# A change to a kernel

A Trainium2 kernel in raw Bass. Each change is traced through the code before it is run; then its result is given, and at the end why.

## The inputs

From the reference program:

~~~python
kernel_name = 'mk_metaformer_d4_conv_nchw256_r4_b13ede'
~~~

The reference program's inputs, by name, type and shape:

~~~text
x: float32 [4, 64, 16, 16]
L0_conv_fc_w: float32 [64, 64]
L0_conv_fc_b: float32 [64]
L0_conv_dist_w: float32 [16, 64]
L0_conv_bn_gamma: float32 [64]
L0_conv_bn_beta: float32 [64]
L0_ffn_router_w: float32 [8, 64]
L0_ffn_w1: float32 [8, 682, 64]
L0_ffn_w2: float32 [8, 64, 682]
L0_ffn_w3: float32 [8, 682, 64]
L1_conv_Wq: float32 [64, 64]
L1_conv_Wk: float32 [16, 64]
L1_conv_Wv: float32 [16, 64]
L1_conv_gamma_q: float32 [64]
L1_conv_beta_q: float32 [64]
L1_conv_gamma_v: float32 [16]
L1_conv_beta_v: float32 [16]
L1_conv_pos_w: float32 [16, 1, 7, 7]
L1_conv_pos_b: float32 [16]
L1_ffn_Wr: float32 [64, 8]
L1_ffn_br: float32 [8]
L1_ffn_W1: float32 [8, 64, 128]
L1_ffn_b1: float32 [8, 128]
L1_ffn_W2: float32 [8, 128, 64]
L1_ffn_b2: float32 [8, 64]
L1_ffn_gamma: float32 [64]
L1_ffn_beta: float32 [64]
L2_conv_w_qkv: float32 [384, 64, 3, 3]
L2_conv_head_scale: float32 [8]
L2_conv_w_out: float32 [64, 128, 1, 1]
L2_conv_gamma: float32 [64]
L2_conv_beta: float32 [64]
L2_ffn_gate_w: float32 [64, 8]
L2_ffn_gate_b: float32 [8]
L2_ffn_w1: float32 [8, 64, 256]
L2_ffn_b1: float32 [8, 256]
L2_ffn_w2: float32 [8, 256, 64]
L2_ffn_b2: float32 [8, 64]
L3_conv_w_l: float32 [32, 64, 3, 3]
L3_conv_s_l: float32 [32]
L3_conv_o_l: float32 [32]
L3_conv_w_r: float32 [32, 64, 3, 3]
L3_conv_s_r: float32 [32]
L3_conv_o_r: float32 [32]
L3_conv_w_t: float32 [32, 64, 3, 3]
L3_conv_s_t: float32 [32]
L3_conv_o_t: float32 [32]
L3_conv_w_b: float32 [32, 64, 3, 3]
L3_conv_s_b: float32 [32]
L3_conv_o_b: float32 [32]
L3_conv_w2: float32 [64, 32, 3, 3]
L3_conv_s2: float32 [64]
L3_conv_o2: float32 [64]
L3_conv_w1: float32 [64, 64, 1, 1]
L3_conv_s1: float32 [64]
L3_conv_o1: float32 [64]
L3_ffn_W_gat: float32 [64, 16]
L3_ffn_att_src: float32 [4, 4]
L3_ffn_att_dst: float32 [4, 4]
L3_ffn_b_gat: float32 [16]
L3_ffn_ln_gamma: float32 [16]
L3_ffn_ln_beta: float32 [16]
L3_ffn_W1: float32 [4, 64, 128]
L3_ffn_b1: float32 [4, 128]
L3_ffn_W2: float32 [4, 128, 64]
L3_ffn_b2: float32 [4, 64]
L3_ffn_edge_index: int32 [2, 262144]
~~~

## The kernel

This version passes the check below. Parts that the changes do not touch are left out, as marked.

~~~python
from contextlib import ExitStack
import numpy as np
import concourse.bass as bass
from concourse import mybir
F32 = mybir.dt.float32
F32R = mybir.dt.float32r
F16 = mybir.dt.float16
I32 = mybir.dt.int32
ALU = mybir.AluOpType
ACT = mybir.ActivationFunctionType
AX = mybir.AxisListType
P = 128
C = 64
B, HH, WW = 4, 16, 16
N = HH * WW
T = B * N
NB = T // P
HALF = 512
BIG = 1.0e30
class Chain:
    def __init__(self, sem):
        self.sem, self.n, self.base = sem, 0, 0
    def __call__(self, eng, ins):
        ins.then_inc(self.sem, 1)
        self.n += 1
        eng.wait_ge(self.sem, self.n + self.base)
    def go_on(self, ins):
        ins.then_inc(self.sem, 1)
# ... lines 29 to 31 left out
class Shared:
    def __init__(self, nc, ctx):
        self.nc, self.ctx, self.sems, self.norms, self.backs, self.pads = nc, ctx, {}, 0, 0, 0
        self.dve_step = Chain(self.sem("dve_step"))
        self.act_step = Chain(self.sem("act_step"))
        sb = lambda name, shape: ctx.enter_context(nc.sbuf_tensor(name, shape, F32))
        self.X = sb("X", [P, NB, C])
# ... lines 39 to 42 left out
        self.XT = sb("XT", [C + 1, T])
        self.Y = sb("Y", [C, T])
        self.Y2 = sb("Y2", [P, HALF])
        self.ident = sb("ident", [P, P])
        self.PS = ctx.enter_context(nc.psum_tensor("PS", [P, 8, HALF], F32))
    def sem(self, name):
        if name not in self.sems:
# ... lines 50 to 56 stand in the diff
def over(ap, shape):
    return ap.unsqueeze(2).broadcast_to(shape)
def norm_vector(v, m, eps):
    k = m.norms + 1
    do = lambda ins: m.dve_step(v, ins)
    var, dev, rdev = (m.stat[:, j, :] for j in range(1, 4))
    full = [P, NB, C]
    for j in range(NB):
        m.dve_step.go_on(v.bn_stats(m.moments[:, j, 0:6], m.X[:, j, :]))
    v.wait_ge(m.dve_step.sem, m.dve_step.n)
    for j in range(NB):
        m.dve_step.go_on(v.bn_aggr(m.moments[:, j, 6:8], m.moments[:, j, 0:6]))
    v.wait_ge(m.dve_step.sem, m.dve_step.n)
    v.tensor_scalar(var.unsqueeze(2), m.moments[:, :, 7:8], eps, None, ALU.add).then_inc(m.sem("norm_var"), 1)
# ... lines 71 to 73 left out
    v.tensor_tensor(m.Xn[:], m.Xn[:], over(rdev, full), ALU.mult).then_inc(m.sem("norm_out"), 1)
    v.wait_ge(m.sem("norm_out"), k)
def norm_scalar(a, m, padded=None):
# ... lines 77 to 79 left out
    for h in range(2):
        a.wait_ge(m.sem("norm_turned"), 2 * (k - 1) + h + 1)
        a.copy(m.XT[0:C, h * HALF:(h + 1) * HALF], m.PS[0:C, h, :]).then_inc(m.sem("norm_xt"), 1)
    if padded is not None:
        a.wait_ge(m.sem("padded_zero"), m.pads + 1)
        for low in range(2):
# ... lines 86 to 92 left out
        last = t.transpose(m.PS[0:C, j // 4, (j % 4) * P:(j % 4 + 1) * P], m.Xn[:, j, :], m.ident[:])
# ... lines 94 to 96 left out
def back_tensor(t, m, stacked=False):
    t.wait_ge(m.sem("y_ready"), m.backs + 1)
    if stacked:
        for j in range(NB // 2):
            last = t.transpose(m.PS[:, 7, j * P:(j + 1) * P], m.Y2[:, j * P:(j + 1) * P], m.ident[:])
    else:
        for j in range(NB):
            last = t.transpose(m.PS[:, 7, j * C:(j + 1) * C], m.Y[:, j * P:(j + 1) * P], m.ident[0:C, 0:C])
    last.then_inc(m.sem("y_turned"), 1)
# ... lines 106 to 110 left out
def back_vector(v, m, stacked=False):
    y, view = turned_result(m, stacked)
    v.wait_ge(m.sem("y_turned"), m.backs + 1)
    m.dve_step(v, v.tensor_tensor(view(m.X), view(m.X), y, ALU.add))
def batch_stats_vector(v, m, rows, src, stats, agg, eps, gamma, beta, scale, shift, tag):
    do = lambda ins: m.dve_step(v, ins)
# ... lines 117 to 129 left out
def softmax_vector(v, m, p, rows, blocks, mx, tag, k):
    do = lambda ins: m.dve_step(v, ins)
    shape = [rows, blocks, 8]
    do(v.tensor_reduce(mx, p, AX.X, ALU.max))
    v.tensor_tensor(p, p, over(mx, shape), ALU.subtract).then_inc(m.sem(tag + "_less_max"), 1)
    v.wait_ge(m.sem(tag + "_exp"), k)
    do(v.tensor_reduce(mx, p, AX.X, ALU.add))
    do(v.reciprocal(mx, mx))
    do(v.tensor_tensor(p, p, over(mx, shape), ALU.mult))
# ... lines 139 to 141 left out
SENTINEL = -1.0e30
def top_mask_vector(v, m, p16, top8, marked, blocks, choices, keep, wide):
    do = lambda ins: m.dve_step(v, ins)
# ... lines 145 to 148 left out
    for b in range(blocks):
        do(v.match_replace(out=marked[:, b, 0:wide + 8 - keep], in_to_replace=top8[:, b, :],
                           in_values=p16[:, b, 0:wide + 8 - keep], imm_value=-2 * BIG))
    do(v.tensor_scalar(marked[:, :, 0:wide], marked[:, :, 0:wide], -1.5 * BIG, None, ALU.is_lt))
def load_stage(nc, m, w):
    with ExitStack() as ctx:
        xc = ctx.enter_context(nc.sbuf_tensor("xc", [C, T], F32))
        loaded = m.sem("loaded")
        block = ctx.enter_context(nc.Block())
        @block.sync
        def _(sp):
            sp.dma_start(m.ident[:], w["ident"]).then_inc(loaded, 16)
            sp.dma_start(xc[:].rearrange("c (b n) -> c b n", b=B), w["x"]).then_inc(loaded, 16)
            sp.dma_start(m.XT[C:C + 1, :], w["ones"]).then_inc(loaded, 16)
            sp.wait_ge(loaded, 48)
        @block.tensor
        def _(t):
            t.wait_ge(loaded, 48)
            for j in range(NB):
                last = t.transpose(m.PS[:, 0, j * C:(j + 1) * C], xc[:, j * P:(j + 1) * P], m.ident[0:C, 0:C])
            last.then_inc(m.sem("x_turned"), 1)
        @block.vector
        def _(v):
            v.wait_ge(m.sem("x_turned"), 1)
            m.dve_step(v, v.tensor_copy(m.X[:], m.PS[:, 0, :].rearrange("p (n c) -> p n c", n=NB)))
def store_stage(nc, m, w, out):
    with ExitStack() as ctx:
        xc = ctx.enter_context(nc.sbuf_tensor("xo", [C, T], F32))
        block = ctx.enter_context(nc.Block())
        @block.tensor
        def _(t):
            for j in range(NB):
                last = t.transpose(m.PS[0:C, j // 4, (j % 4) * P:(j % 4 + 1) * P], m.X[:, j, :], m.ident[:])
            last.then_inc(m.sem("out_turned"), 1)
        @block.vector
        def _(v):
            v.wait_ge(m.sem("out_turned"), 1)
            v.tensor_copy(xc[:].rearrange("c (k f) -> c k f", k=2), m.PS[0:C, 0:2, :]).then_inc(m.sem("out_ready"), 1)
        @block.sync
        def _(sp):
            sp.wait_ge(m.sem("out_ready"), 1)
            sp.dma_start(out, xc[:].rearrange("c (b n) -> c b n", b=B)).then_inc(m.sem("stored"), 16)
            sp.wait_ge(m.sem("stored"), 16)
# ... lines 192 to 198 stand in the diff
        dist_w, fc_w, bn = sb("dist_w", [C, EMB]), sb("fc_w", [C + 1, C]), sb("bn", [C, 2])
        left, right = sb("left", [DIST_ROWS, T]), sb("right", [DIST_ROWS, T])
        near = sb("near", [P, NB, N])
        work = sb("work", [P, NB, N])
        top8 = sb("top8", [P, NB, 3, 8])
        lin = sb("lin", [P, NB, C + 1])
        edge = sb("edge", [P, NB, C + 1])
        incT = sb("incT", [P, NB, N])
        deg = sb("deg", [P, 2, NB])
        mixed = sb("mixed", [P, NB, C])
# ... lines 209 to 214 stand in the diff
            sp.dma_start(dist_w[:], w["l0_dist_w"]).then_inc(S("w"), 16)
# ... lines 216 to 223 stand in the diff
                g.memset(buf[:], 0.0).then_inc(S("minus"), 1)
# ... lines 225 to 230 stand in the diff
            a.wait_ge(S("emb"), 1)
            for h in range(2):
                half = slice(h * HALF, (h + 1) * HALF)
                if h == 0:
                    a.wait_ge(S("minus"), 4)
                a.copy(right[0:EMB, half], m.PS[0:EMB, 2 + h, :]).then_inc(S("rows"), 1)
                a.mul(left[0:EMB, half], m.PS[0:EMB, 2 + h, :], 2.0).then_inc(S("rows"), 1)
                a.activation(left[32:32 + EMB, half], m.PS[0:EMB, 2 + h, :], ACT.Square).then_inc(S("rows"), 1)
                a.activation(right[64:64 + EMB, half], m.PS[0:EMB, 2 + h, :], ACT.Square).then_inc(S("rows"), 1)
            a.wait_ge(S("lin"), 1)
            a.copy(lin[:, :, 0:C], m.PS[:, 6, :].rearrange("p (n c) -> p n c", n=NB)).then_inc(S("lin_sb"), 1)
            for b in range(B):
                a.wait_ge(S("inc_turned"), b + 1)
                a.copy(incT[:, 2 * b:2 * b + 2, :], m.PS[:, 2 + b, :].rearrange("p (a n) -> p a n", a=2)).then_inc(S("incT"), 1)
            batch_stats_scalar(a, m, C, agg, "l0c_bn")
            a.wait_ge(m.sem("l0c_bn_affine"), 1)
            for h in range(2):
                part = slice(h * HALF, (h + 1) * HALF)
                a.activation(lo[:, part], m.PS[0:C, h, :], ACT.Identity, bias=aff[:, 1:2], scale=aff[:, 0:1]).then_inc(S("act"), 1)
                a.activation(sig[:, part], m.PS[0:C, h, :], ACT.Sigmoid, bias=aff[:, 1:2], scale=aff[:, 0:1]).then_inc(S("act"), 1)
# ... lines 251 to 298 left out
        def _(v):
# ... lines 300 to 303 left out
            for b in range(B):
# ... lines 305 to 307 left out
                step = m.dve_step
# ... lines 309 to 320 left out
            for j in range(2):
                for b in range(B):
                    d = work[:, 2 * b + j, j * P:(j + 1) * P]
                    ins = v.tensor_tensor(d, d, m.ident[:], ALU.max)
                    if (j, b) == (1, B - 1):
                        ins.then_inc(S("inc"), 1)
# ... lines 327 to 333 left out
            for h in range(2):
                ins = v.tensor_tensor(edge[:, 4 * h:4 * h + 4, 0:C], edge_ps[:, h, :, 0:C], over(deg[:, 0, 4 * h:4 * h + 4], [P, 4, C]), ALU.mult)
                ins.then_inc(S("edge_sb"), 1) if h else do(ins)
# ... lines 337 to 349 left out
            v.tensor_tensor(m.Y[:], lo[:], sig[:], ALU.mult).then_inc(m.sem("y_ready"), 1)
            back_vector(v, m)
    m.norms += 1
    m.backs += 1
# ... lines 354 to 540 stand in the diff
VG = P // KD
PAD1 = R1 // 2
def l1_conv_stage(nc, m, w):
    with ExitStack() as ctx:
        sb = lambda name, shape, dt=F32: ctx.enter_context(nc.sbuf_tensor("l1c_" + name, shape, dt))
        raw7, raw = sb("raw7", [2 * C, VD]), sb("raw", [2 * C, 7, P])
        hi7, lo7, hi, lo = sb("hi7", [2 * C, VD], F32R), sb("lo7", [2 * C, VD], F32R), sb("hi", [2 * C, 7, P], F32R), sb("lo", [2 * C, 7, P], F32R)
        xs, zeros = sb("xs", [2 * C, T], F32R), sb("zeros", [2 * C, 2])
# ... lines 549 to 551 left out
        pick = sb("pick", [P, HEADS1, 2, C])
# ... lines 553 to 561 left out
        S = lambda name: m.sem("l1c_" + name)
        rows_of = lambda j: VD if j == 0 else P
        bank = lambda j: 2 + 2 * (j % 3)
        block = ctx.enter_context(nc.Block())
        @block.sync
        def _(sp):
            for k in range(2):
                half = slice(k * C, (k + 1) * C)
# ... lines 570 to 592 left out
                g.tensor_tensor(high, whole, nothing.broadcast_to(whole.shape), ALU.add).then_inc(S("hi"), 1)
                g.wait_ge(S("hi"), k + 1)
                g.tensor_tensor(low, whole, high, ALU.subtract).then_inc(S("split"), 1)
# ... lines 596 to 629 left out
        def _(a):
# ... lines 631 to 633 left out
            def take(j):
                a.wait_ge(S("proj"), j + 1)
                a.copy(proj[:, j - 1, :].rearrange("p (k f) -> p k f", k=2), m.PS[:, bank(j):bank(j) + 2, :]).then_inc(S("taken"), 1)
# ... lines 637 to 644 left out
            for b in range(B):
                img = m.PS[0:VD, bank(0) + b // 2, (b % 2) * N:(b % 2 + 1) * N].rearrange("c (h w) -> c h w", h=HH)
                ins = a.activation(vimg[:, b, PAD1:PAD1 + HH, PAD1:PAD1 + WW], img, ACT.Identity, bias=aff7[:, 0, 1:2], scale=aff7[:, 0, 0:1])
# ... lines 648 to 677 left out
            v.tensor_tensor(xs[C:2 * C, :], m.XT[0:C, :], xs[0:C, :], ALU.subtract).then_inc(S("xs"), 1)
# ... lines 679 to 724 left out
            v.tensor_copy(m.Y[:].rearrange("c (k f) -> c k f", k=2), m.PS[0:C, 0:2, :]).then_inc(m.sem("y_ready"), 1)
# ... lines 726 to 730 left out
def l1_ffn_stage(nc, m, w):
    with ExitStack() as ctx:
        sb = lambda name, shape, dt=F32: ctx.enter_context(nc.sbuf_tensor("l1f_" + name, shape, dt))
        wr, br = sb("wr", [C, E1]), sb("br", [B, E1])
        raw, b1 = sb("raw", [2 * C, E1, F1]), sb("b1", [F1, E1])
        hi, lo = sb("hi", [2 * C, E1, F1], F32R), sb("lo", [2 * C, E1, F1], F32R)
        xs = sb("xs", [2 * C, T], F32R)
        zeros, zero = sb("zeros", [2 * C, 2]), sb("zero", [1, HALF])
        w2, b2 = sb("w2", [F1, E1, C]), sb("b2", [E1, C])
# ... lines 740 to 743 left out
        rt, mx = sb("rt", [B, 1, 16]), sb("mx", [B, 1])
        cap, capm = sb("cap", [B, E1]), sb("capm", [B, E1])
        top8, mark = sb("top8", [B, 1, 8]), sb("mark", [B, 1, 16])
        gateT, gateW = sb("gateT", [E1, B]), sb("gateW", [P, B, E1])
        w2g = sb("w2g", [F1, B, E1, C])
        hid = sb("hid", [P, 2 * E1, HALF])
        b2g = sb("b2g", [2 * C, B // 2])
        R = sb("R", [P, NB, C])
        S = lambda name: m.sem("l1f_" + name)
        nw = 8
        steps = [(h, e) for e in range(E1) for h in range(2)]
        block = ctx.enter_context(nc.Block())
        @block.sync
        def _(sp):
            for k in range(2):
                sp.dma_start(raw[k * C:(k + 1) * C, :, :], w["l1_w1"]).then_inc(S("raw"), 16)
            for dst, src in ((wr, "l1_wr"), (br, "l1_br"), (b1, "l1_b1"), (w2, "l1_w2"), (b2, "l1_b2"),
                             (lnw, "l1_ln"), (pickb, "pick4"), (ones, "ones4")):
                sp.dma_start(dst[:], w[src]).then_inc(S("w"), 16)
# ... lines 763 to 771 left out
                g.tensor_tensor(hi[:, part, :], raw[:, part, :], zeros[:, 0:1].unsqueeze(2).broadcast_to(shape), ALU.add).then_inc(S("hi"), 1)
                g.wait_ge(S("hi"), k + 1)
                g.tensor_tensor(lo[:, part, :], raw[:, part, :], hi[:, part, :], ALU.subtract).then_inc(S("split"), 1)
        @block.tensor
        def _(t):
            def up(j):
                h, e = steps[j]
                t.wait_ge(S("split"), e // (E1 // 2) + 1)
                if j >= 2:
                    t.wait_ge(S("hid"), j - 1)
                for part in (hi, lo):
                    last = t.matmul(m.PS[:, 2 + j % 2, :], part[:, e, :], xs[:, h * HALF:(h + 1) * HALF], start=(part is hi), stop=(part is lo))
                last.then_inc(S("up"), 1)
# ... lines 785 to 834 left out
                ins.then_inc(m.sem("y_ready"), 1) if s else m.act_step(a, ins)
# ... lines 836 to 846 left out
            v.tensor_tensor(xs[C:2 * C, :], m.XT[0:C, :], xs[0:C, :], ALU.subtract).then_inc(S("xs"), 1)
# ... lines 848 to 867 left out
            v.tensor_scalar(rt[:, 0, 0:E1], rt[:, 0, 0:E1], mx[:, 0:1], None, ALU.mult).then_inc(S("gate"), 1)
# ... lines 869 to 873 left out
            v.wait_ge(m.sem("y_turned"), m.backs + 1)
# ... lines 875 to 896 left out
PAIRS = [(dy, dx) for dy in (0, 2) for dx in range(3)]
QUAD = 32
def l2_conv_stage(nc, m, w):
    with ExitStack() as ctx:
        sb = lambda name, shape: ctx.enter_context(nc.sbuf_tensor("l2c_" + name, shape, F32))
# ... lines 902 to 922 left out
        S = lambda name: m.sem("l2c_" + name)
        nw = 8
        steps = [(s, g) for s in range(2) for g in range(HEADS2)]
        n = len(steps)
        block = ctx.enter_context(nc.Block())
        @block.sync
        def _(sp):
            for dst, src in ((hs, "l2_hs"), (dis, "dis"), (wqkv, "l2_wqkv"), (parity, "parity"), (head, "head"), (head8, "head8"),
                             (wo, "l2_wo"), (bn, "l2_bn")):
                sp.dma_start(dst[:], w[src]).then_inc(S("w"), 16)
# ... lines 933 to 1048 left out
            a.activation(m.Y[:], m.Y[:], ACT.Relu).then_inc(m.sem("y_ready"), 1)
        @block.gpsimd
        def _(g_):
            g_.memset(xp[:], 0.0).then_inc(m.sem("padded_zero"), 1)
            g_.wait_ge(m.sem("padded_zero"), m.pads + 1)
# ... lines 1054 to 1119 left out
        sb = lambda name, shape, dt=F32: ctx.enter_context(nc.sbuf_tensor("l2f_" + name, shape, dt))
        gw = sb("gw", [C + 1, E2])
        raw, w2, b1, b2 = sb("raw", [2 * C, E2, F2]), sb("w2", [P, E2, 2, C]), sb("b1", [P, E2, 2]), sb("b2", [E2, C])
        hi, lo = sb("hi", [2 * C, E2, F2], F32R), sb("lo", [2 * C, E2, F2], F32R)
        xs = sb("xs", [2 * C, T], F32R)
        zeros = sb("zeros", [2 * C, 2])
        prob, top8, mark = sb("prob", [P, NB, 16]), sb("top8", [P, NB, 8]), sb("mark", [P, NB, 16])
        mx, oh, chosen = sb("mx", [P, NB]), sb("oh", [P, NB, E2]), sb("chosen", [P, NB, E2], I32)
        prb, kept = sb("prb", [P, NB]), sb("kept", [P, NB])
        ohT, one, count = sb("ohT", [E2, T]), sb("one", [E2, T]), sb("count", [E2, T])
        hid = sb("hid", [P, 4, HALF])
        y, flag = sb("y", [P, NB, C]), sb("flag", [P, NB, C], I32)
        fill = sb("fill", [P, 3, NB, C])
        S = lambda name: m.sem("l2f_" + name)
        steps = [(e, h, j) for e in range(E2) for h in range(2) for j in range(2)]
        blocks = lambda bank: m.PS[:, bank, :].rearrange("p (n c) -> p n c", n=NB)
        full = [P, NB, C]
        block = ctx.enter_context(nc.Block())
        @block.sync
        def _(sp):
            for r in range(2):
                sp.dma_start(raw[r * C:(r + 1) * C, :, :], w["l2_w1"]).then_inc(S("raw"), 16)
            for dst, src in ((gw, "l2_gw"), (b1, "l2_b1"), (w2, "l2_w2"), (b2, "l2_b2")):
                sp.dma_start(dst[:], w[src]).then_inc(S("w"), 16)
        @block.gpsimd
        def _(g):
            g.memset(zeros[:], 0.0).then_inc(S("zeros"), 1)
            g.wait_ge(S("zeros"), 1)
            g.wait_ge(S("raw"), 32)
            for e in range(E2):
                g.tensor_tensor(hi[:, e, :], raw[:, e, :], zeros[:, 0:1].broadcast_to([2 * C, F2]), ALU.add).then_inc(S("hi"), 1)
                g.wait_ge(S("hi"), e + 1)
                g.tensor_tensor(lo[:, e, :], raw[:, e, :], hi[:, e, :], ALU.subtract).then_inc(S("split"), 1)
# ... lines 1153 to 1169 left out
            def down(q):
                e, h, j = steps[q]
                if h == 0 and j == 0 and e >= 2:
                    t.wait_ge(S("y"), e - 1)
                t.wait_ge(S("hid"), q + 1)
                for k in range(NB // 2):
                    last = t.matmul(blocks(6 + e % 2)[:, 4 * h + k, :], hid[:, q % 4, k * P:(k + 1) * P], w2[:, e, j, :],
                                    start=(h == 0 and j == 0 and k == 0), stop=(h == 1 and j == 1 and k == NB // 2 - 1), skip_group_check=True)
                last.then_inc(S("down"), 1)
# ... lines 1179 to 1220 left out
            v.tensor_tensor(xs[C:2 * C, :], m.XT[0:C, :], xs[0:C, :], ALU.subtract).then_inc(S("xs"), 1)
# ... lines 1222 to 1260 left out
KB = SEGW // P
# ... lines 1262 to 1269 left out
        sb = lambda name, shape, dt=F32: ctx.enter_context(nc.sbuf_tensor("l3k_" + name, shape, dt))
# ... lines 1271 to 1273 left out
        self.below, self.fill, self.groups = sb("below", [P, SEGS + 1]), sb("fill", [P, SEGS]), sb("groups", [P, GROUPS])
# ... lines 1275 to 1278 left out
    def sem(self, name):
        return self.m.sem("l3k_" + name)
    def load(self, sp, w):
        for j in range(2):
            sp.dma_start(self.edge[:, j, :], w["edges"][j].rearrange("(p n) -> p n", p=P)).then_inc(self.sem("w"), 16)
    def code_vector(self, v):
        S, do, edge, code, key = self.sem, lambda ins: self.m.dve_step(v, ins), self.edge, self.code, self.key
        v.wait_ge(S("w"), 32)
        do(v.tensor_scalar(key[:], edge[:, 1, :], float(T), 1.0, ALU.mult, ALU.add))
        do(v.scalar_tensor_tensor(out=code[:], in0=edge[:, 0, :], scalar=float(T - 1), in1=key[:], op0=ALU.min, op1=ALU.add))
        do(v.tensor_scalar(key[:], code[:], float(SEGS * CODES), None, ALU.is_le))
        do(v.tensor_reduce(self.groups[:], key[:].rearrange("p (g n) -> p g n", g=GROUPS), AX.X, ALU.add))
        v.tensor_reduce(self.most[:, 0:1], self.groups[:], AX.X, ALU.add).then_inc(S("fill"), 1)
        v.tensor_reduce(self.most[:, 1:2], self.groups[:], AX.X, ALU.max).then_inc(S("fill"), 1)
        do(v.memset(self.packed[:], 0.0))
        do(v.scalar_tensor_tensor(out=key[:], in0=code[:], scalar=float(SEGS * CODES), in1=code[:], op0=ALU.is_le, op1=ALU.mult))
# ... lines 1295 to 1306 left out
        t.wait_ge(self.sem("fill"), 2)
# ... lines 1308 to 1310 left out
        S, do, m = self.sem, lambda ins: self.m.dve_step(v, ins), self.m
# ... lines 1312 to 1360 left out
        def _(sp):
            for dst, src in ((w4, "l3_w4"), (w2, "l3_w2"), (w1, "l3_w1"), (so4, "l3_so4"), (so, "l3_so"), (keep, "keep")):
                sp.dma_start(dst[:], w[src]).then_inc(S("w"), 16)
            codes.load(sp, w)
        @block.gpsimd
        def _(g):
            g.memset(xp[:], 0.0).then_inc(m.sem("padded_zero"), 1)
            g.wait_ge(m.sem("padded_zero"), m.pads + 1)
            g.memset(pp[:], 0.0).then_inc(S("pp_zero"), 1)
# ... lines 1370 to 1440 left out
        def _(sp):
            sp.dma_start(iota[:], w["iota"]).then_inc(S("w"), 16)
            for dst, src in ((wg, "l3_wg"), (vecs, "l3_vecs")):
                sp.dma_start(dst[:], w[src]).then_inc(m.sem("l3f_w"), 16)
# ... lines 1445 to 1530 left out
            def take(s):
                a.wait_ge(S("segment"), s + 1)
                for k in range(KB):
                    for h in range(2):
                        a.copy(count[:, KB * s + k, h * HALF:(h + 1) * HALF], m.PS[:, 2 * KB * (s % AGO) + 2 * k + h, :]).then_inc(S("count"), 1)
# ... lines 1536 to 1561 left out
def l3_stage(nc, m, w):
    with ExitStack() as outer:
        count = outer.enter_context(nc.sbuf_tensor("l3_count", [P, NB, T], F32))
# ... lines 1565 to 1574 left out
def l3_attend(nc, m, w, ctx, count, countT, wg, vecs):
# ... lines 1576 to 1609 left out
    def _(sp):
        sp.dma_start(ring[0:16, 0, :], w["pick16"]).then_inc(S("picks"), 16)
        sp.dma_start(ring[0:8, 1, 0:HALF], w["pick8"]).then_inc(S("picks"), 16)
        for dst, src in ((w1[:], w["l3_fw1"]), (b1[:], w["l3_fb1"]), (w2[:], w["l3_fw2"]), (b2[:], w["l3_fb2"].unsqueeze(0))):
            sp.dma_start(dst, src).then_inc(S("experts_w"), 16)
    @block.gpsimd
    def _(g):
        with g.Fori(0, NB // 2) as i:
            for u in range(RING3):
                if u % HEADS3 in POOL_HEADS:
                    g.wait_ge(S("exp"), RING3 * i + (u + 1))
                    g.sem_inc(S("pool_turn"), 1)
                    g.tensor_tensor(ring[:, u, :], ring[:, u, :], counts_of(i, u), ALU.mult).then_inc(S("e_pool"), 1)
# ... lines 1623 to 1689 left out
    def _(a):
# ... lines 1691 to 1713 left out
        def turn(i, u, last=False):
# ... lines 1715 to 1732 left out
    def _(v):
# ... lines 1734 to 1762 left out
        for q in range(8):
            h, f = q // 2, q % 2
            half = slice(f * HALF, (f + 1) * HALF)
# ... lines 1766 to 1785 left out
        def turn(i, u, last=False):
# ... lines 1787 to 1804 left out
        full = [P, NB, HF3]
# ... lines 1806 to 1823 left out
        do(v.tensor_reduce(mx[:], score[:, :, 0:E3], AX.X, ALU.max))
        v.tensor_tensor(score[:, :, 0:E3], score[:, :, 0:E3], over(mx[:], [P, NB, E3]), ALU.subtract).then_inc(S("less_max"), 1)
        v.wait_ge(S("top_exp"), 1)
        do(v.tensor_tensor(gate[:], score[:, :, 0:E3], mark[:, :, 0:E3], ALU.mult))
        do(v.tensor_reduce(mx[:], gate[:], AX.X, ALU.add))
        do(v.reciprocal(mx[:], mx[:]))
        do(v.tensor_tensor(gate[:], gate[:], over(mx[:], [P, NB, E3]), ALU.mult))
        v.wait_ge(S("experts"), 1)
        gated = lambda e: ring[:, e, 0:HALF].rearrange("p (n c) -> p n c", n=NB)
        for e in range(E3):
# ... lines 1834 to 1845 stand in the diff
def tap_pairs(taps):
    rest = taps.shape[3:]
    out = np.zeros((2, C, len(PAIRS)) + rest, np.float32)
    for j, (dy, dx) in enumerate(PAIRS):
        for low in range(2):
            if dy + low < 3:
                out[low, :, j] = taps[dy + low, dx]
    return out.reshape((P, len(PAIRS)) + rest)
def layout(i):
    f = np.float32
    a = {k: np.asarray(v) for k, v in i.items()}
    w = {"ident": np.eye(P, dtype=f), "ones": np.ones((1, T), f),
         "sel16": np.tile(np.repeat(np.eye(8, dtype=f), C, axis=1), (2, 1)).reshape(16, 8, C)}
# ... lines 1859 to 1882 left out
    pick = np.zeros((VG, KD, HEADS1, 2, HEADS1, 2, VG), f)
# ... lines 1884 to 1896 left out
    w["pick16"] = np.tile(np.repeat(np.eye(8, dtype=f), P, axis=1), (2, 1))
# ... lines 1898 to 1945 left out
~~~

## The check

Each version is built for the chip and then run in the instruction-level simulator with its race detector on. The run must end, and the outputs must be finite and agree with the reference within bounds. A version can fail by a data race, a semaphore race, a deadlock, NaN or inf, wrong values, a read of memory that it has not written, or a refusal by the build. The simulator fills memory that was never written with NaN and refuses most reads of bytes that still belong to an earlier tile.

## Change 1, to the kernel above

~~~diff
--- before.py
+++ after.py
@@ -50,7 +50,7 @@
             self.sems[name] = self.nc.alloc_semaphore(name)
         return self.sems[name]
     def retire(self):
-        kept = ("dve_step", "act_step", "norm_", "y_", "padded_zero")
+        kept = ("dve_step", "act_step", "norm_", "y_", "padded_zero", "early_")
         done = [n for n in self.sems if not n.startswith(kept)]
         self.nc.clear_and_free_semaphores([self.sems.pop(n) for n in done])
         self.nc.all_engine_barrier()
@@ -192,7 +192,7 @@
 EMB, NEAR = 16, 24
 FAR2 = float(np.nextafter(np.float32(100.0), np.float32(200.0)))
 DIST_ROWS = 64 + EMB
-def l0_conv_stage(nc, m, w):
+def l0_conv_stage(nc, m, w, ew):
     k = m.norms + 1
     with ExitStack() as ctx:
         sb = lambda name, shape: ctx.enter_context(nc.sbuf_tensor("l0c_" + name, shape, F32))
@@ -209,6 +209,7 @@
         stats, agg, aff = sb("stats", [C, 2, 6]), sb("agg", [C, 8]), sb("aff", [C, 2])
         sig, lo = sb("sig", [C, T]), sb("lo", [C, T])
         S = lambda name: m.sem("l0c_" + name)
+        ew.whole(nc, ctx)
         block = ctx.enter_context(nc.Block())
         @block.sync
         def _(sp):
@@ -216,8 +217,10 @@
             sp.dma_start(fc_w[:], w["l0_fc_w"]).then_inc(S("w"), 16)
             sp.dma_start(bn[:], w["l0_bn"]).then_inc(S("w"), 16)
             sp.wait_ge(S("w"), 48)
+            ew.load(sp, w)
         @block.gpsimd
         def _(g):
+            ew.ready(g)
             for k, buf in enumerate((left, right)):
                 if k:
                     g.wait_ge(S("minus"), 2 * k)
@@ -225,6 +228,8 @@
                 g.wait_ge(S("minus"), 2 * k + 1)
                 at = 64 if buf is left else 32
                 g.memset(buf[at:at + EMB, :], -1.0).then_inc(S("minus"), 1)
+            g.wait_ge(S("minus"), 4)
+            ew.split(g)
         @block.scalar
         def _(a):
             norm_scalar(a, m)
@@ -354,187 +359,268 @@
 E0, HID = 8, 682
 HP = -(-HID // -(-HID // P))
 HT = [(j * HP, min(HP, HID - j * HP)) for j in range(-(-HID // HP))]
-RING0 = 3
-def l0_ffn_stage(nc, m, w):
+RAWS = 2
+RING0, HIDS, LAG = 3, 4, 3
+class L0Weights:
+    def __init__(self, nc, ctx, m):
+        sb = lambda name, shape, dt=F32: ctx.enter_context(nc.sbuf_tensor("l0w_" + name, shape, dt))
+        self.m = m
+        self.hi, self.lo = sb("hi", [2 * C, E0, 2, HID], F32R), sb("lo", [2 * C, E0, 2, HID], F32R)
+        self.w2p = sb("w2p", [P, E0, len(HT), 2 * C], F32R)
+        self.rw, self.sel = sb("rw", [C, E0]), sb("sel", [2 * E0, E0, P])
+        self.zeros = sb("zeros", [P, 2])
+    def whole(self, nc, ctx):
+        sb = lambda name, shape: ctx.enter_context(nc.sbuf_tensor("l0w_" + name, shape, F32))
+        self.raw = [sb(f"raw{s}", [2 * C, 2, HID]) for s in range(RAWS)]
+        self.w2 = sb("w2", [P, E0, len(HT), C])
+    def sem(self, name):
+        return self.m.sem("early_" + name)
+    def load(self, sp, w):
+        S, full, tail = self.sem, HT[:-1], HT[-1]
+        sp.wait_ge(S("w2_zero"), 1)
+        for e in range(E0):
+            if e >= RAWS:
+                sp.wait_ge(S("split"), e - RAWS + 1)
+            for k, name in enumerate(("l0_w1", "l0_w3")):
+                for r in range(2):
+                    sp.dma_start(self.raw[e % RAWS][r * C:(r + 1) * C, k, :], w[name][e]).then_inc(S(f"raw{e % RAWS}"), 16)
+            sp.dma_start(self.w2[0:HP, e, 0:len(full), :], w["l0_w2"][e, 0:len(full) * HP, :].rearrange("(k p) c -> p k c", p=HP)).then_inc(S(f"w2_{e % RAWS}"), 16)
+            sp.dma_start(self.w2[0:tail[1], e, len(full), :], w["l0_w2"][e, tail[0]:HID, :]).then_inc(S(f"w2_{e % RAWS}"), 16)
+            if e == 0:
+                sp.dma_start(self.rw[:], w["l0_rw"]).then_inc(S("rw"), 16)
+                sp.dma_start(self.sel[:], w["pick16"].rearrange("r (e p) -> r e p", e=E0)).then_inc(S("rw"), 16)
+    def ready(self, g):
+        g.memset(self.w2[:, :, len(HT) - 1, :], 0.0).then_inc(self.sem("w2_zero"), 1)
+        g.memset(self.zeros[:], 0.0).then_inc(self.sem("zeros"), 1)
+        g.wait_ge(self.sem("zeros"), 1)
+    def split(self, g):
+        S = self.sem
+        for e in range(E0):
+            raw, hi, lo = self.raw[e % RAWS], self.hi[:, e], self.lo[:, e]
+            g.wait_ge(S(f"raw{e % RAWS}"), 64 * (e // RAWS + 1))
+            g.tensor_tensor(hi, raw[:], self.zeros[:].unsqueeze(2).broadcast_to([2 * C, 2, HID]), ALU.add).then_inc(S("hi"), 1)
+            g.wait_ge(S("hi"), 2 * e + 1)
+            g.tensor_tensor(lo, raw[:], hi, ALU.subtract).then_inc(S("split"), 1)
+            w2, high, low = self.w2[0:HP, e], self.w2p[0:HP, e, :, 0:C], self.w2p[0:HP, e, :, C:2 * C]
+            g.wait_ge(S(f"w2_{e % RAWS}"), 32 * (e // RAWS + 1))
+            g.tensor_tensor(high, w2, self.zeros[0:HP, 0:1].unsqueeze(2).broadcast_to([HP, len(HT), C]), ALU.add).then_inc(S("hi"), 1)
+            g.wait_ge(S("hi"), 2 * e + 2)
+            g.tensor_tensor(low, w2, high, ALU.subtract).then_inc(S("split2"), 1)
+def l0_ffn_stage(nc, m, w, ew):
     with ExitStack() as ctx:
         sb = lambda name, shape, dt=F32: ctx.enter_context(nc.sbuf_tensor("l0f_" + name, shape, dt))
-        rw, sel, pick = sb("rw", [C, E0]), sb("sel", [2 * E0, E0, C]), sb("pick", [2 * E0, E0, C], F32R)
+        pick = sb("pick", [2 * E0, E0, P], F32R)
         gate_hi, pair = sb("gate_hi", [P, NB, E0], F32R), sb("pair", [P, NB, 2 * E0])
         prob, top8, mark = sb("prob", [P, NB, 16]), sb("top8", [P, NB, 8]), sb("mark", [P, NB, 16])
         mx, gate, gateT = sb("mx", [P, NB]), sb("gate", [P, NB, E0]), sb("gateT", [2 * E0, T], F32R)
-        xg = sb("xg", [C, 4, T])
         xs = sb("xs", [2 * C, T], F32R)
-        xgs = sb("xgs", [2 * C, E0, T], F32R)
-        raw = [sb(f"raw{s}", [2 * C, 2, HID]) for s in range(2)]
-        hi = [sb(f"hi{s}", [2 * C, 2, HID], F32R) for s in range(2)]
-        lo = [sb(f"lo{s}", [2 * C, 2, HID], F32R) for s in range(2)]
-        w2 = [sb(f"w2_{s}", [P, len(HT), C]) for s in range(2)]
-        silu, hid = sb("silu", [P, RING0, HALF]), sb("hid", [P, RING0, HALF])
-        zero, zeros = sb("zero", [1, HALF]), sb("zeros", [2 * C, 2])
+        silu, hid = sb("silu", [P, RING0, HALF]), sb("hid", [P, HIDS, HALF])
+        hid_hi, hid_lo = sb("hid_hi", [P, HIDS, HALF], F32R), sb("hid_lo", [P, HIDS, HALF], F32R)
+        ysb, part, acc = sb("ysb", [P, 2, 2, HALF]), sb("part", [P, 2, HALF]), sb("acc", [P, 2, HALF])
+        fold = sb("fold", [P, C])
         S = lambda name: m.sem("l0f_" + name)
-        full, tail = HT[:-1], HT[-1]
-        steps = [(s, j, h) for s in range(2) for j in range(len(HT)) for h in range(2)]
+        NJ = len(HT)
+        steps = [(e, h, j) for e in range(E0) for h in range(2) for j in range(NJ)]
         n = len(steps)
+        slots = [("logits", 0)]
+        for q, (e, h, j) in enumerate(steps):
+            slots.append(("step", q))
+            if (e, h, j) == (0, 1, NJ - 1):
+                slots.append(("turn", 0))
+            if e >= 1 and (h, j) == (1, 2):
+                slots.append(("gate", e - 1))
+        slots.append(("gate", E0 - 1))
+        slot_of = {s: r for r, s in enumerate(slots)}
+        banks = lambda r: (2 + 2 * (r % RING0), 3 + 2 * (r % RING0))
+        by_dve = [q % 4 == 2 and q >= 2 * NJ for q in range(n)]
+        low_count = lambda q: (S("low_dve") if by_dve[q] else S("low_pool"), sum(x == by_dve[q] for x in by_dve[:q + 1]))
         block = ctx.enter_context(nc.Block())
-        def load(sp, e, s):
-            for k, name in enumerate(("l0_w1", "l0_w3")):
-                for r in range(2):
-                    sp.dma_start(raw[s][r * C:(r + 1) * C, k, :], w[name][bass.ds(e, 1)].rearrange("e c h -> (e c) h")).then_inc(S(f"raw{s}"), 16)
-        def load2(sp, e, s):
-            sp.dma_start(w2[s][0:HP, 0:len(full), :], w["l0_w2"][bass.ds(e, 1), 0:len(full) * HP, :].rearrange("e (k p) c -> (e p) k c", p=HP)).then_inc(S(f"w2_{s}"), 16)
-            sp.dma_start(w2[s][0:tail[1], len(full), :], w["l0_w2"][bass.ds(e, 1), tail[0]:HID, :].rearrange("e p c -> (e p) c")).then_inc(S(f"w2_{s}"), 16)
-        @block.sync
-        def _(sp):
-            sp.dma_start(rw[:], w["l0_rw"]).then_inc(S("w"), 16)
-            sp.dma_start(sel[:], w["sel16"]).then_inc(S("w"), 16)
-            for s in range(2):
-                load(sp, s, s)
-                load2(sp, s, s)
-            with sp.Fori(0, E0 // 2 - 1) as i:
-                for s in range(2):
-                    sp.wait_ge(S("split"), 2 * i + (s + 1))
-                    load(sp, 2 * i + (2 + s), s)
-                    sp.wait_ge(S("slot_free"), 2 * i + (s + 3))
-                    load2(sp, 2 * i + (2 + s), s)
-        def split(g, i, s):
-            g.wait_ge(S(f"raw{s}"), 64 * i + 64)
-            g.wait_ge(S("slot_free"), 2 * i + (s + 1))
-            g.tensor_tensor(hi[s][:], raw[s][:], zeros[:].unsqueeze(2).broadcast_to([2 * C, 2, HID]), ALU.add).then_inc(S("hi"), 1)
-            g.wait_ge(S("hi"), 2 * i + (s + 1))
-            g.tensor_tensor(lo[s][:], raw[s][:], hi[s][:], ALU.subtract).then_inc(S("split"), 1)
         @block.gpsimd
         def _(g):
-            g.memset(zeros[:], 0.0).then_inc(S("zeros"), 1)
-            g.wait_ge(S("zeros"), 1)
-            for s in range(2):
-                split(g, 0, s)
-            for e in range(1, E0, 2):
-                g.wait_ge(*((S("split"), 2) if e == 1 else (S("xgs_lo_odd"), e // 2)))
-                g.wait_ge(S("xgs_hi"), e + 1)
-                g.tensor_tensor(xgs[C:2 * C, e, :], xg[:, e % 4, :], xgs[0:C, e, :], ALU.subtract).then_inc(S("xgs_lo_odd"), 1)
-            g.wait_ge(S("xgs_lo_odd"), E0 // 2)
-            with g.Fori(0, E0 // 2 - 1) as i:
-                for s in range(2):
-                    split(g, i + 1, s)
+            def add(e, h):
+                g.wait_ge(S("part"), 2 * e + h + 1)
+                if e == 0:
+                    g.tensor_tensor(acc[:, h, :], part[:, h, :], ew.zeros[:, 0:1].broadcast_to([P, HALF]), ALU.add).then_inc(S("acc"), 1)
+                else:
+                    g.wait_ge(S("acc"), 2 * (e - 1) + h + 1)
+                    g.tensor_tensor(acc[:, h, :], acc[:, h, :], part[:, h, :], ALU.add).then_inc(S("acc"), 1)
+            for q, (e, h, j) in enumerate(steps):
+                k = HT[j][1]
+                if not by_dve[q]:
+                    g.wait_ge(S("hid_hi"), q + 1)
+                    if q >= HIDS:
+                        g.wait_ge(S("down"), q - HIDS + 1)
+                    g.tensor_tensor(hid_lo[0:k, q % HIDS, :], hid[0:k, q % HIDS, :], hid_hi[0:k, q % HIDS, :], ALU.subtract).then_inc(S("low_pool"), 1)
+                if e >= 1 and h == 1 and j >= NJ - 2:
+                    add(e - 1, j - (NJ - 2))
         @block.tensor
         def _(t):
             norm_tensor(t, m)
-            t.wait_ge(S("zero"), 1)
-            t.matmul(m.PS[:, 0, :], zero[:, 0:P], zero[:], start=True, stop=False, skip_group_check=True).then_inc(S("slot_free"), 2)
-            t.wait_ge(S("w"), 32)
+            def fill(r):
+                kind, at = slots[r]
+                if r >= RING0:
+                    t.wait_ge(S("free"), r - RING0 + 1)
+                one, two = banks(r)
+                if kind == "logits":
+                    t.wait_ge(m.sem("early_rw"), 32)
+                    for j in range(NB):
+                        last = t.matmul(m.PS[:, one, j * E0:(j + 1) * E0], m.XT[0:C, j * P:(j + 1) * P], ew.rw[:], start=True, stop=True)
+                elif kind == "turn":
+                    t.wait_ge(S("gate"), 1)
+                    for j in range(NB):
+                        last = t.transpose(m.PS[0:2 * E0, (one, two)[j // 4], (j % 4) * P:(j % 4 + 1) * P], pair[:, j, :], m.ident[:])
+                elif kind == "gate":
+                    if at == 0:
+                        t.wait_ge(S("gateT"), 1)
+                        t.wait_ge(S("pick"), 1)
+                    for h in range(2):
+                        last = t.matmul(m.PS[:, (one, two)[h], :], pick[:, at, :], gateT[:, h * HALF:(h + 1) * HALF], start=True, stop=True)
+                else:
+                    e, h, j = steps[at]
+                    if at == 0:
+                        t.wait_ge(S("xs"), 2)
+                    if h == 0 and j == 0:
+                        t.wait_ge(m.sem("early_split"), e + 1)
+                    a, k = HT[j]
+                    for z in range(2):
+                        for half in (ew.hi, ew.lo):
+                            last = t.matmul(m.PS[0:k, (one, two)[z], :], half[:, e, z, a:a + k], xs[:, h * HALF:(h + 1) * HALF],
+                                            start=(half is ew.hi), stop=(half is ew.lo))
+                last.then_inc(S("up"), 1)
+            def down(q):
+                e, h, j = steps[q]
+                k = HT[j][1]
+                if h == 0 and j == 0:
+                    t.wait_ge(m.sem("early_split2"), e + 1)
+                if j == 0 and 2 * e + h >= 2:
+                    t.wait_ge(S("ysb"), 2 * e + h - 1)
+                t.wait_ge(S("hid_hi"), q + 1)
+                for x in (hid_hi, hid_lo):
+                    if x is hid_lo:
+                        t.wait_ge(*low_count(q))
+                    last = t.matmul(m.PS[:, h, :], ew.w2p[0:k, e, j, :], x[0:k, q % HIDS, :],
+                                    start=(j == 0 and x is hid_hi), stop=(j == NJ - 1 and x is hid_lo))
+                last.then_inc(S("down"), 1)
+            for r, (kind, at) in enumerate(slots):
+                fill(r)
+                if kind == "step" and at >= LAG:
+                    down(at - LAG)
+            for q in range(n - LAG, n):
+                down(q)
+            t.wait_ge(S("acc"), 2 * E0)
+            t.wait_ge(S("fold"), 1)
             for j in range(NB):
-                last = t.matmul(m.PS[:, 2, j * E0:(j + 1) * E0], m.XT[0:C, j * P:(j + 1) * P], rw[:], start=True, stop=True)
-            last.then_inc(S("logits"), 1)
-            t.wait_ge(S("gate"), 1)
-            for j in range(NB):
-                last = t.transpose(m.PS[0:2 * E0, 6 + j // 4, (j % 4) * P:(j % 4 + 1) * P], pair[:, j, :], m.ident[:])
-            last.then_inc(S("gate_turned"), 1)
-            t.wait_ge(S("gateT"), 1)
-            t.wait_ge(S("pick"), 1)
-            for e in range(E0):
-                for h in range(2):
-                    if e >= 2:
-                        t.wait_ge(S("xg"), 2 * (e - 1))
-                    last = t.matmul(m.PS[0:C, 2 + 2 * (e % 2) + h, :], pick[:, e, :], gateT[:, h * HALF:(h + 1) * HALF], start=True, stop=True)
-                last.then_inc(S("gate_wide"), 1)
-            t.wait_ge(S("xs"), 2)
-            t.wait_ge(S("xgs_lo"), E0 // 2)
-            t.wait_ge(S("xgs_lo_odd"), E0 // 2)
-            with t.Fori(0, E0 // 2) as i:
-                def up(q):
-                    s, j, h = steps[q]
-                    at, k = HT[j]
-                    if h == 0 and j == 0:
-                        t.wait_ge(S("split"), 2 * i + (s + 1))
-                    if q >= RING0:
-                        t.wait_ge(S("hid"), n * i + (q - RING0 + 1))
-                    half = slice(h * HALF, (h + 1) * HALF)
-                    for z in range(2):
-                        x = xs[:, half] if z == 0 else xgs[:, bass.ds(2 * i + s, 1), half].rearrange("c e n -> c (e n)")
-                        for part in (hi, lo):
-                            last = t.matmul(m.PS[0:k, 2 + 2 * (q % RING0) + z, :], part[s][:, z, at:at + k], x, start=(part is hi), stop=(part is lo))
-                    last.then_inc(S("up"), 1)
-                def down(q):
-                    s, j, h = steps[q]
-                    k = HT[j][1]
-                    if h == 0 and j == 0:
-                        t.wait_ge(S(f"w2_{s}"), 32 * i + 32)
-                    t.wait_ge(S("hid"), n * i + (q + 1))
-                    ins = t.matmul(m.PS[h * C:(h + 1) * C, 0, :], w2[s][0:k, j, :], hid[0:k, q % RING0, :], start=False, stop=False,
-                                   skip_group_check=True)
-                    ins.then_inc(S("y"), 1)
-                    return ins
-                up(0)
-                up(1)
-                for q in range(n):
-                    if q + 2 < n:
-                        up(q + 2)
-                    down(q)
-                    if q in (n // 2 - 1, n - 1):
-                        t.matmul(m.PS[:, 1, 0:4], zero[:, 0:P], zero[:, 0:4], start=True, stop=True).then_inc(S("slot_free"), 1)
-            t.matmul(m.PS[:, 0, :], zero[:, 0:P], zero[:], start=False, stop=True, skip_group_check=True).then_inc(S("sum"), 1)
-            back_tensor(t, m, stacked=True)
+                last = t.matmul(m.PS[:, 7, j * C:(j + 1) * C], acc[:, j // 4, (j % 4) * P:(j % 4 + 1) * P], fold[:], start=True, stop=True)
+            last.then_inc(m.sem("y_turned"), 1)
         @block.scalar
         def _(a):
             norm_scalar(a, m)
             a.wait_ge(m.sem("norm_xt"), 2 * m.norms + 2)
             a.copy(xs[0:C, :], m.XT[0:C, :]).then_inc(S("xs"), 1)
+            a.wait_ge(m.sem("early_rw"), 32)
+            a.copy(pick[:], ew.sel[:]).then_inc(S("pick"), 1)
             softmax_scalar(a, m, prob[:, :, 0:E0], "l0f", 1)
-            a.wait_ge(S("w"), 32)
-            a.copy(pick[:], sel[:]).then_inc(S("pick"), 1)
-            a.wait_ge(S("gate_turned"), 1)
-            a.copy(gateT[:].rearrange("e (k f) -> e k f", k=2), m.PS[0:2 * E0, 6:8, :]).then_inc(S("gateT"), 1)
-            for e in range(E0):
-                a.wait_ge(S("xg"), 2 * e + 2)
-                a.copy(xgs[0:C, e, :], xg[:, e % 4, :]).then_inc(S("xgs_hi"), 1)
-            with a.Fori(0, E0 // 2) as i:
-                for q, (s, j, h) in enumerate(steps):
-                    k = HT[j][1]
-                    a.wait_ge(S("up"), n * i + (q + 1))
-                    if q >= RING0:
-                        a.wait_ge(S("hid"), n * i + (q - RING0 + 1))
-                    a.activation(silu[0:k, q % RING0, :], m.PS[0:k, 2 + 2 * (q % RING0), :], ACT.Silu).then_inc(S("silu"), 1)
+            def high(q):
+                k = HT[steps[q][2]][1]
+                a.wait_ge(S("free"), slot_of["step", q] + 1)
+                if q >= HIDS:
+                    a.wait_ge(S("down"), q - HIDS + 1)
+                a.copy(hid_hi[0:k, q % HIDS, :], hid[0:k, q % HIDS, :]).then_inc(S("hid_hi"), 1)
+            def take(e, h):
+                if e >= 2:
+                    a.wait_ge(S("part"), 2 * (e - 2) + h + 1)
+                a.wait_ge(S("down"), (2 * e + h + 1) * NJ)
+                a.copy(ysb[:, e % 2, h, :], m.PS[:, h, :]).then_inc(S("ysb"), 1)
+            for r, (kind, q) in enumerate(slots):
+                if kind != "step":
+                    continue
+                e, h, j = steps[q]
+                k = HT[j][1]
+                a.wait_ge(S("up"), r + 1)
+                if q >= RING0:
+                    a.wait_ge(S("free"), slot_of["step", q - RING0] + 1)
+                a.activation(silu[0:k, q % RING0, :], m.PS[0:k, banks(r)[0], :], ACT.Silu).then_inc(S("silu"), 1)
+                if q:
+                    high(q - 1)
+                if j == LAG and q > LAG:
+                    take(*((e, 0) if h else (e - 1, 1)))
+            high(n - 1)
+            take(E0 - 1, 1)
         @block.vector
         def _(v):
             do = lambda ins: m.dve_step(v, ins)
-            v.memset(zero[:], 0.0).then_inc(S("zero"), 1)
+            go = m.dve_step.go_on
+            def upto():
+                v.wait_ge(m.dve_step.sem, m.dve_step.n)
+            def routing(at):
+                both = (2 * at % NB, 2 * at % NB + 1)
+                if at < 4:
+                    for b in both:
+                        go(v.max(top8[:, b, :], prob[:, b, 0:E0 + 6]))
+                elif at == 4:
+                    upto()
+                    do(v.memset(top8[:, :, 2:8], SENTINEL))
+                    for b in range(2):
+                        go(v.match_replace(out=mark[:, b, 0:E0 + 6], in_to_replace=top8[:, b, :], in_values=prob[:, b, 0:E0 + 6], imm_value=-2 * BIG))
+                elif at < 8:
+                    for b in both:
+                        go(v.match_replace(out=mark[:, b, 0:E0 + 6], in_to_replace=top8[:, b, :], in_values=prob[:, b, 0:E0 + 6], imm_value=-2 * BIG))
+                elif at == 8:
+                    upto()
+                    do(v.tensor_scalar(mark[:, :, 0:E0], mark[:, :, 0:E0], -1.5 * BIG, None, ALU.is_lt))
+                    do(v.tensor_tensor(gate[:], prob[:, :, 0:E0], mark[:, :, 0:E0], ALU.mult))
+                    do(v.tensor_reduce(mx[:], gate[:], AX.X, ALU.add))
+                elif at == 9:
+                    do(v.tensor_scalar(mx[:], mx[:], 1e-9, None, ALU.add))
+                    do(v.reciprocal(mx[:], mx[:]))
+                    do(v.tensor_tensor(gate[:], gate[:], over(mx[:], [P, NB, E0]), ALU.mult))
+                elif at == 10:
+                    do(v.tensor_copy(gate_hi[:], gate[:]))
+                    do(v.tensor_copy(pair[:, :, 0:E0], gate_hi[:]))
+                    v.tensor_tensor(pair[:, :, E0:2 * E0], gate[:], gate_hi[:], ALU.subtract).then_inc(S("gate"), 1)
+            do(v.memset(prob[:, :, E0:E0 + 6], SENTINEL))
+            v.tensor_tensor(fold[:], m.ident[:, 0:C], m.ident[:, C:2 * C], ALU.add).then_inc(S("fold"), 1)
             norm_vector(v, m, 1e-5)
-            v.wait_ge(S("logits"), 1)
-            do(v.tensor_copy(prob[:, :, 0:E0], m.PS[:, 2, 0:NB * E0].rearrange("p (n e) -> p n e", n=NB)))
-            softmax_vector(v, m, prob[:, :, 0:E0], P, NB, mx[:], "l0f", 1)
-            top_mask_vector(v, m, prob, top8, mark, NB, E0, 2, E0)
-            do(v.tensor_tensor(gate[:], prob[:, :, 0:E0], mark[:, :, 0:E0], ALU.mult))
-            do(v.tensor_reduce(mx[:], gate[:], AX.X, ALU.add))
-            do(v.tensor_scalar(mx[:], mx[:], 1e-9, None, ALU.add))
-            do(v.reciprocal(mx[:], mx[:]))
-            do(v.tensor_tensor(gate[:], gate[:], over(mx[:], [P, NB, E0]), ALU.mult))
-            do(v.tensor_copy(gate_hi[:], gate[:]))
-            do(v.tensor_copy(pair[:, :, 0:E0], gate_hi[:]))
-            v.tensor_tensor(pair[:, :, E0:2 * E0], gate[:], gate_hi[:], ALU.subtract).then_inc(S("gate"), 1)
             v.wait_ge(S("xs"), 1)
             v.tensor_tensor(xs[C:2 * C, :], m.XT[0:C, :], xs[0:C, :], ALU.subtract).then_inc(S("xs"), 1)
-            def low_half(e):
-                v.wait_ge(S("xgs_hi"), e + 1)
-                v.tensor_tensor(xgs[C:2 * C, e, :], xg[:, e % 4, :], xgs[0:C, e, :], ALU.subtract).then_inc(S("xgs_lo"), 1)
-            for e in range(E0):
-                v.wait_ge(S("gate_wide"), e + 1)
-                if e >= 4:
-                    v.wait_ge(S("xgs_lo_odd" if e % 2 else "xgs_lo"), e // 2 - 1)
-                for h in range(2):
-                    half = slice(h * HALF, (h + 1) * HALF)
-                    v.tensor_tensor(xg[:, e % 4, half], m.PS[0:C, 2 + 2 * (e % 2) + h, :], m.XT[0:C, half], ALU.mult).then_inc(S("xg"), 1)
-                if e % 2:
-                    low_half(e - 1)
-            with v.Fori(0, E0 // 2) as i:
-                for q, (s, j, h) in enumerate(steps):
+            v.wait_ge(S("up"), 1)
+            v.tensor_copy(prob[:, :, 0:E0], m.PS[:, banks(0)[0], 0:NB * E0].rearrange("p (n e) -> p n e", n=NB)).then_inc(S("free"), 1)
+            v.wait_ge(S("free"), 1)
+            softmax_vector(v, m, prob[:, :, 0:E0], P, NB, mx[:], "l0f", 1)
+            for r, (kind, at) in enumerate(slots[1:], 1):
+                one, two = banks(r)
+                if kind == "turn":
+                    v.wait_ge(S("up"), r + 1)
+                    v.tensor_copy(gateT[:].rearrange("e (k f) -> e k f", k=2), m.PS[0:2 * E0, one:two + 1, :]).then_inc(S("gateT"), 1)
+                    v.wait_ge(S("gateT"), 1)
+                    v.sem_inc(S("free"), 1)
+                elif kind == "gate":
+                    v.wait_ge(S("up"), r + 1)
+                    for h in range(2):
+                        v.wait_ge(S("ysb"), 2 * at + h + 1)
+                        if at:
+                            v.wait_ge(S("acc"), 2 * (at - 1) + h + 1)
+                        v.tensor_tensor(part[:, h, :], ysb[:, at % 2, h, :], m.PS[:, (one, two)[h], :], ALU.mult).then_inc(S("part"), 1)
+                    v.wait_ge(S("part"), 2 * at + 2)
+                    v.sem_inc(S("free"), 1)
+                    if at == E0 - 1:
+                        for h in range(2):
+                            v.wait_ge(S("acc"), 2 * (E0 - 1) + h)
+                            v.tensor_tensor(acc[:, h, :], acc[:, h, :], part[:, h, :], ALU.add).then_inc(S("acc"), 1)
+                else:
+                    e, h, j = steps[at]
                     k = HT[j][1]
-                    v.wait_ge(S("silu"), n * i + (q + 1))
-                    if q >= RING0:
-                        v.wait_ge(S("y"), n * i + (q - RING0 + 1))
-                    v.tensor_tensor(hid[0:k, q % RING0, :], silu[0:k, q % RING0, :], m.PS[0:k, 3 + 2 * (q % RING0), :], ALU.mult).then_inc(S("hid"), 1)
-            v.wait_ge(S("sum"), 1)
-            v.tensor_copy(m.Y2[:], m.PS[:, 0, :]).then_inc(m.sem("y_ready"), 1)
-            back_vector(v, m, stacked=True)
+                    v.wait_ge(S("silu"), at + 1)
+                    if at >= HIDS:
+                        v.wait_ge(S("down"), at - HIDS + 1)
+                    v.tensor_tensor(hid[0:k, at % HIDS, :], silu[0:k, at % RING0, :], m.PS[0:k, two, :], ALU.mult).then_inc(S("free"), 1)
+                    if at and by_dve[at - 1]:
+                        b = at - 1
+                        kb = HT[steps[b][2]][1]
+                        v.wait_ge(S("hid_hi"), b + 1)
+                        v.tensor_tensor(hid_lo[0:kb, b % HIDS, :], hid[0:kb, b % HIDS, :], hid_hi[0:kb, b % HIDS, :], ALU.subtract).then_inc(S("low_dve"), 1)
+                    routing(at)
+            back_vector(v, m)
     m.norms += 1
     m.backs += 1
 KD, HEADS1, VD, R1 = 16, 4, 16, 7
@@ -1834,12 +1920,18 @@
             do(v.tensor_tensor(gated(e), expert[:, :, e, :], gate[:, :, e:e + 1].broadcast_to([P, NB, C]), ALU.mult))
         for e in range(E3):
             do(v.tensor_tensor(m.X[:], m.X[:], gated(e), ALU.add))
-STAGES = [l0_conv_stage, l0_ffn_stage, l1_conv_stage, l1_ffn_stage, l2_conv_stage, l2_ffn_stage, l3_stage]
-def build(nc, w, out, upto=None):
+STAGES = [l1_conv_stage, l1_ffn_stage, l2_conv_stage, l2_ffn_stage, l3_stage]
+def build(nc, w, out):
     with ExitStack() as ctx:
         m = Shared(nc, ctx)
         load_stage(nc, m, w)
-        for stage in STAGES[:upto]:
+        with ExitStack() as early:
+            ew = L0Weights(nc, early, m)
+            l0_conv_stage(nc, m, w, ew)
+            m.retire()
+            l0_ffn_stage(nc, m, w, ew)
+            m.retire()
+        for stage in STAGES:
             stage(nc, m, w)
             m.retire()
         store_stage(nc, m, w, out)
~~~

### Trace

1. Hunks in order.
 - `retire` now keeps `early_` semaphores.
 - `l0_conv_stage` takes `ew`, allocates `raw0`, `raw1` and `w2`, and calls `ew.load` on SP and `ew.ready`, `ew.split` on GpSimd.
 - `L0Weights` is new: `hi`, `lo`, `w2p`, `rw`, `sel`, `zeros`, semaphores `early_*`.
 - `l0_ffn_stage` is rewritten: gates are applied after the down product, ring banks are 2 to 7, sums sit in banks 0 and 1, `acc` is folded into bank 7. `Y2`, `back_tensor` and the `y_ready` increment leave this stage.
 - `build` runs the two l0 stages inside `early`, then the other `STAGES`.

2. Shapes. HID=682 gives six tiles, HP=114, `HT` = five of 114 and (570, 112). NJ=6, n=96 steps, slots = 1+96+1+8 = 106. `w2[0:HP, e]` reads rows 112 and 113 of tile 5, which no DMA writes. The memset of `w2[:, :, len(HT) - 1, :]` covers them, and `sp.wait_ge(S("w2_zero"), 1)` puts the DMAs after it.

3. Does conv still fit in SBUF? Early persistent: 2·43,648 + 24,576 + 32 + 4,096 + 8 = 116,008. `raw` 10,912 and `w2` 12,288 give 139,208. The l0c buffers printed come to 48,416. Shared's printed buffers are 12,800, plus `Xn` and `sq` 2,048 each and small unseen `stat` and `moments`. The sum is near 205,000 against about 212,992 usable, a margin beyond 5 KiB. The ffn stage holds about 61,984 + 116,008 + 17,300, also inside. Space closes.

4. `raw` reuse. For e=2, SP waits `split`≥1. That increment comes from the `lo` subtraction of expert 0, whose GpSimd wait on `raw0`≥64 is earlier, and the `hi` op is earlier and waited on. Slot 0 is free, and the new `raw0` increments follow the old wait.

5. Are the `w2_` counters ordered in the same way? For expert 0, GpSimd increments `split`, and only then runs `g.wait_ge(S("w2_0"), 32)`. SP needs only `split`≥1 to issue expert 2's `w2` DMAs, which also add 32 to `w2_0`. Nothing makes SP wait for that GpSimd wait or for expert 0's two `w2` DMAs. The Trainium skill's DMA page states that completion is not FIFO per issuing engine and that two in-flight DMAs sharing a semaphore can fill each other's count. Expert 3 against expert 1 on `w2_1` is the same (`split`≥2 precedes the wait). This is a semaphore hazard, exposed only if expert 0's small `w2` transfers are still outstanding after two GpSimd passes over 1,364 elements.

6. Ring banks. `banks(0)`=(2,3), `banks(1)`=(4,5), `banks(2)`=(6,7). Fill r waits `free`≥r−2. `free` rises once per slot: logits, each step's product, and a `sem_inc` after `gateT` or after both `part` writes. Step slot r=3 waits `free`≥1, after DVE's logits copy. Step products read both halves' partner bank after `silu`, so ScalarE's read is over too. The ring closes.

7. Banks 0 and 1. For (e,h)=(1,0), `down` waits `ysb`≥1, given by `take(0,0)` after `down`≥6. For (7,1) it waits `ysb`≥14. First use follows the norm read of `PS[0:C, h]`, since `xs`≥2 depends on the `XT` copies. Accumulation starts at j=0 with `hid_hi` and stops at j=5 with `hid_lo`, and only one group is open per bank. No conflict there.

8. Can the three-way schedule lock? At (1,1,3), q=21, ScalarE waits `down`≥18, which is `down(17)`. TensorE issues it after fill of step 20, and it needs `hid_hi`≥18, already issued by ScalarE. The gate slot 0 sits after step 20 and needs `ysb`≥2, from `take(0,1)` at q=15. GpSimd's `add(0,0)` at (1,1,4) needs `part`≥1 from that slot. Last: DVE's own adds wait `acc`≥14 and ≥15, bringing 16, which matches `t.wait_ge(S("acc"), 2 * E0)`. No cycle inside the stage.

9. Low halves. `low_count(q)` counts prior steps of the same class inclusively. For q=14, `by_dve` is true (14%4=2, 14≥12) and the target is `low_dve`≥1, produced at DVE step 15. `down(14)` is issued after fill of step 17, whose `free` target is met by slots up to step 14, or the turn. DVE reaches step 15 independently. `hid_lo` reuse on DVE at q=18 follows the `down`≥q−3 wait in the step code. That closes as well.

10. Fold. `acc` holds high products in rows 0–63 and low in 64–127, and `fold` adds the two identities. Eight matmuls write `PS[:, 7, j*C...]`. Bank 7's last ring use is slot 104, read before `down(95)` can start. `y_turned` is incremented once, so `back_vector` with `m.backs`=1 sees its target 2 and the stage ends.

11. Who now raises `y_ready`? The removed block held `v.tensor_copy(m.Y2[:], m.PS[:, 0, :]).then_inc(m.sem("y_ready"), 1)` and `back_tensor(t, m, stacked=True)`. The new stage raises only `y_turned`, yet keeps `m.backs += 1`. `y_ready` is among the kept names (`"y_"`), so it is never cleared. After l0 conv, `y_ready`=1 and `backs`=1. After l0 ffn, `y_ready`=1 and `backs`=2.

12. Next stage, l1 conv. It raises `y_ready` once with its copy into `m.Y`, giving 2. `back_tensor` waits `t.wait_ge(m.sem("y_ready"), m.backs + 1)`, which is 3. The call inside l1 conv is in omitted lines, but its printed `y_ready` increment on `m.Y` serves that helper. DVE then awaits `y_turned`, and the following stages that could raise `y_ready` lie behind this stage's end. Could a spare increment exist earlier? The load stage has none, and l0 conv's printed code raises it once. Nothing closes it: TensorE waits for ever.

13. Weighing. The missing `y_ready` increment stops l1 conv on every schedule. The `w2_` counter sharing lies earlier in the program but depends on DMA timing to be exposed, and on how strictly the detector orders increments against waits. The certain fault is ranked first: the forecast is a hang in l1 conv at `y_ready`≥3, with a semaphore race on `early_w2_0` as the main alternative.

Verdict before the run: it deadlocks (chance of passing: 5 in 100).

### Result

The version failed with a semaphore race.

~~~text
SemaphoreRace: SP (I-113) increments semaphore 107:early_w2_0 from 32 to 48 and is not ordered after Pool (I-168)'s wait for it >= 32, which can be met by SP (I-98) (incremented it to 16), SP (I-99) (incremented it to 32) and also by SP (I-99) (incremented it to 32) and this update: on hardware the wait may pass after either.
~~~

## Trying a fix

Step 5 found this race: SP I-98 and I-99 are expert 0's `w2` DMAs, I-113 is expert 2's first, and Pool I-168 waits for 32. SP needs `split2`, raised after that wait, before reuse. Steps 11 and 12's missing `y_ready` increment is mended too.

~~~diff
--- before.py
+++ after.py
@@ -385,4 +385,6 @@
                 for r in range(2):
                     sp.dma_start(self.raw[e % RAWS][r * C:(r + 1) * C, k, :], w[name][e]).then_inc(S(f"raw{e % RAWS}"), 16)
+            if e >= RAWS:
+                sp.wait_ge(S("split2"), e - RAWS + 1)
             sp.dma_start(self.w2[0:HP, e, 0:len(full), :], w["l0_w2"][e, 0:len(full) * HP, :].rearrange("(k p) c -> p k c", p=HP)).then_inc(S(f"w2_{e % RAWS}"), 16)
             sp.dma_start(self.w2[0:tail[1], e, len(full), :], w["l0_w2"][e, tail[0]:HID, :]).then_inc(S(f"w2_{e % RAWS}"), 16)
@@ -621,4 +623,5 @@
                         v.tensor_tensor(hid_lo[0:kb, b % HIDS, :], hid[0:kb, b % HIDS, :], hid_hi[0:kb, b % HIDS, :], ALU.subtract).then_inc(S("low_dve"), 1)
                     routing(at)
+            v.sem_inc(m.sem("y_ready"), 1)
             back_vector(v, m)
     m.norms += 1
~~~

Every reuse of `early_w2_0` and `early_w2_1` now follows Pool's earlier wait through `split2`. Pool reaches that increment from loads already issued, so the new wait closes no cycle. The second edit makes `y_ready` 2 after l0 ffn and 3 in l1 conv, as `m.backs` requires; TensorE still waits for `acc` before the fold. No space is added. A hidden race in the rewritten ring, or the closely filled SBUF, remains the main risk. Chance of passing: 77 in 100.

The patched version passed the check.

The patched version passed; it was not run on a chip. The patch cures the race. It orders slightly more than the count needs: `w2` has its own region per expert, yet expert e's two `w2` loads now wait for expert e−2's whole `w2` split, not only for Pool's wait. The raw loads of expert e+1 already waited for a `split` that Pool raises later than that. One `w2` semaphore per expert, waited for at 32, would mend the race too. No run tested the `y_ready` hunk alone or showed the hang. The `back_tensor` call in l1 conv is in left-out lines, so that hang, and the need for that hunk, are inferred from the helper and the printed counts.

## Why change 1 failed

For a wait for at least a count, an uncounted increment that can meet it in a counted one's place is safe only when ordered after the wait or after the increments counted. The message applies that rule. The Trainium skill's DMA page supports it, so on a chip GpSimd could read expert 0's `w2` before all of it landed (not run). Before the change, `load2` in the loop waited for a `slot_free` count that TensorE reached only after its own `w2` wait.

The trace in hindsight. Step 5 found the fault, down to `w2_0`, the `split` ≥ 1 gate and the missing order. Step 13 went wrong: it called the shared counter dependent on DMA timing and put the `y_ready` hang first. The message rejects an increment that is "not ordered after" a wait, so the verdict follows from missing order, not from whether expert 0's transfers are slow. Step 5's closing clause, "exposed only if", carried the same assumption. `ew.load` and `ew.split` run in `l0_conv_stage`, two stages before the predicted hang in l1 conv, so the race is met first.

The second fault, of steps 11 and 12, was not reached by the failing run. The patched version lacks it: `v.sem_inc(m.sem("y_ready"), 1)` restores the count. That line only counts, since nothing ties it to the last `acc` addition; the fold is protected by `t.wait_ge(S("acc"), 2 * E0)`. The sums in step 8 recount correctly.

To carry over. When DMA loads move to a prefetch that shares a rotating semaphore, check that the wait gating the next load follows the consumer's wait on that same semaphore, not just a wait on a sibling buffer. If that order is missing, and the load is not ordered after the counted transfers either, rank it as a certain checker failure rather than a timing chance.
